# DLRM tower on raw Bass: new start-up split schedule, partly doubled z buffer, and MLP matmuls spread thinly over the next chunk's steps

A Trainium2 kernel in raw Bass, reviewed for correctness before it was run.

## The reference

~~~python
import numpy as np
import jax
import jax.numpy as jnp
def _softmax(x, axis=-1):
    return jax.nn.softmax(x, axis=axis)
def _gelu(x):
    return jax.nn.gelu(x, approximate=True)
def _silu(x):
    return jax.nn.silu(x)
def _sigmoid(x):
    return jax.nn.sigmoid(x)
def _layernorm(x, axis=-1, eps=1e-05):
    m = jnp.mean(x, axis=axis, keepdims=True)
    v = jnp.var(x, axis=axis, keepdims=True)
    return (x - m) / jnp.sqrt(v + eps)
def _scatter_add(tgt, idx, src, axis=0):
    return tgt.at[idx].add(src)
def _segment_sum(src, seg, n):
    return jax.ops.segment_sum(src, seg, n)
kernel_name = 'mk_dlrm_tower_d1_rec_r8_cf8154'
def setup_inputs(seed: int=0):
    np.random.seed(seed)
    _w = jnp.asarray
    def _rec_inputs():
        import jax
        import jax.numpy as jnp
        _tk = jax.random.key(seed)
        dense_ctx = jax.random.normal(jax.random.fold_in(_tk, 190), (2048, 16), jnp.float32)
        ids = jnp.stack([jax.random.randint(jax.random.fold_in(_tk, 200 + f), (2048,), 0, v, jnp.int32) for f, v in enumerate([1250, 1250, 125000, 125000, 125000, 1250, 1000, 125000, 12500, 12500, 1000, 1250, 125000, 1250, 12500, 1250, 12500, 12500, 1000, 1000, 1250, 1000, 125000, 12500, 12500, 1250, 1250, 1000, 1250, 12500, 1000, 1250, 12500, 1000, 1250, 12500, 1000, 12500, 1250, 1250])], axis=1)
        tbl_0 = 0.05 * jax.random.normal(jax.random.fold_in(_tk, 500 + 0), (1250, 32), jnp.float32)
        tbl_1 = 0.05 * jax.random.normal(jax.random.fold_in(_tk, 500 + 1), (1250, 32), jnp.float32)
        tbl_2 = 0.05 * jax.random.normal(jax.random.fold_in(_tk, 500 + 2), (125000, 32), jnp.float32)
        tbl_3 = 0.05 * jax.random.normal(jax.random.fold_in(_tk, 500 + 3), (125000, 32), jnp.float32)
        tbl_4 = 0.05 * jax.random.normal(jax.random.fold_in(_tk, 500 + 4), (125000, 32), jnp.float32)
        tbl_5 = 0.05 * jax.random.normal(jax.random.fold_in(_tk, 500 + 5), (1250, 32), jnp.float32)
        tbl_6 = 0.05 * jax.random.normal(jax.random.fold_in(_tk, 500 + 6), (1000, 32), jnp.float32)
        tbl_7 = 0.05 * jax.random.normal(jax.random.fold_in(_tk, 500 + 7), (125000, 32), jnp.float32)
        tbl_8 = 0.05 * jax.random.normal(jax.random.fold_in(_tk, 500 + 8), (12500, 32), jnp.float32)
        tbl_9 = 0.05 * jax.random.normal(jax.random.fold_in(_tk, 500 + 9), (12500, 32), jnp.float32)
        tbl_10 = 0.05 * jax.random.normal(jax.random.fold_in(_tk, 500 + 10), (1000, 32), jnp.float32)
        tbl_11 = 0.05 * jax.random.normal(jax.random.fold_in(_tk, 500 + 11), (1250, 32), jnp.float32)
        tbl_12 = 0.05 * jax.random.normal(jax.random.fold_in(_tk, 500 + 12), (125000, 32), jnp.float32)
        tbl_13 = 0.05 * jax.random.normal(jax.random.fold_in(_tk, 500 + 13), (1250, 32), jnp.float32)
        tbl_14 = 0.05 * jax.random.normal(jax.random.fold_in(_tk, 500 + 14), (12500, 32), jnp.float32)
        tbl_15 = 0.05 * jax.random.normal(jax.random.fold_in(_tk, 500 + 15), (1250, 32), jnp.float32)
        tbl_16 = 0.05 * jax.random.normal(jax.random.fold_in(_tk, 500 + 16), (12500, 32), jnp.float32)
        tbl_17 = 0.05 * jax.random.normal(jax.random.fold_in(_tk, 500 + 17), (12500, 32), jnp.float32)
        tbl_18 = 0.05 * jax.random.normal(jax.random.fold_in(_tk, 500 + 18), (1000, 32), jnp.float32)
        tbl_19 = 0.05 * jax.random.normal(jax.random.fold_in(_tk, 500 + 19), (1000, 32), jnp.float32)
        tbl_20 = 0.05 * jax.random.normal(jax.random.fold_in(_tk, 500 + 20), (1250, 32), jnp.float32)
        tbl_21 = 0.05 * jax.random.normal(jax.random.fold_in(_tk, 500 + 21), (1000, 32), jnp.float32)
        tbl_22 = 0.05 * jax.random.normal(jax.random.fold_in(_tk, 500 + 22), (125000, 32), jnp.float32)
        tbl_23 = 0.05 * jax.random.normal(jax.random.fold_in(_tk, 500 + 23), (12500, 32), jnp.float32)
        tbl_24 = 0.05 * jax.random.normal(jax.random.fold_in(_tk, 500 + 24), (12500, 32), jnp.float32)
        tbl_25 = 0.05 * jax.random.normal(jax.random.fold_in(_tk, 500 + 25), (1250, 32), jnp.float32)
        tbl_26 = 0.05 * jax.random.normal(jax.random.fold_in(_tk, 500 + 26), (1250, 32), jnp.float32)
        tbl_27 = 0.05 * jax.random.normal(jax.random.fold_in(_tk, 500 + 27), (1000, 32), jnp.float32)
        tbl_28 = 0.05 * jax.random.normal(jax.random.fold_in(_tk, 500 + 28), (1250, 32), jnp.float32)
        tbl_29 = 0.05 * jax.random.normal(jax.random.fold_in(_tk, 500 + 29), (12500, 32), jnp.float32)
        tbl_30 = 0.05 * jax.random.normal(jax.random.fold_in(_tk, 500 + 30), (1000, 32), jnp.float32)
        tbl_31 = 0.05 * jax.random.normal(jax.random.fold_in(_tk, 500 + 31), (1250, 32), jnp.float32)
        tbl_32 = 0.05 * jax.random.normal(jax.random.fold_in(_tk, 500 + 32), (12500, 32), jnp.float32)
        tbl_33 = 0.05 * jax.random.normal(jax.random.fold_in(_tk, 500 + 33), (1000, 32), jnp.float32)
        tbl_34 = 0.05 * jax.random.normal(jax.random.fold_in(_tk, 500 + 34), (1250, 32), jnp.float32)
        tbl_35 = 0.05 * jax.random.normal(jax.random.fold_in(_tk, 500 + 35), (12500, 32), jnp.float32)
        tbl_36 = 0.05 * jax.random.normal(jax.random.fold_in(_tk, 500 + 36), (1000, 32), jnp.float32)
        tbl_37 = 0.05 * jax.random.normal(jax.random.fold_in(_tk, 500 + 37), (12500, 32), jnp.float32)
        tbl_38 = 0.05 * jax.random.normal(jax.random.fold_in(_tk, 500 + 38), (1250, 32), jnp.float32)
        tbl_39 = 0.05 * jax.random.normal(jax.random.fold_in(_tk, 500 + 39), (1250, 32), jnp.float32)
        _rk = jax.random.fold_in(_tk, 7)
        W_top1 = 0.0354441 * jax.random.normal(jax.random.fold_in(_tk, 801), (796, 512), jnp.float32)
        W_top2 = 0.0441942 * jax.random.normal(jax.random.fold_in(_tk, 802), (512, 256), jnp.float32)
        W_top3 = 0.0625 * jax.random.normal(jax.random.fold_in(_tk, 803), (256, 1), jnp.float32)
        b_top1 = jnp.zeros((512,), jnp.float32)
        b_top2 = jnp.zeros((256,), jnp.float32)
        return (dense_ctx, ids, tbl_0, tbl_1, tbl_2, tbl_3, tbl_4, tbl_5, tbl_6, tbl_7, tbl_8, tbl_9, tbl_10, tbl_11, tbl_12, tbl_13, tbl_14, tbl_15, tbl_16, tbl_17, tbl_18, tbl_19, tbl_20, tbl_21, tbl_22, tbl_23, tbl_24, tbl_25, tbl_26, tbl_27, tbl_28, tbl_29, tbl_30, tbl_31, tbl_32, tbl_33, tbl_34, tbl_35, tbl_36, tbl_37, tbl_38, tbl_39, W_top1, b_top1, W_top2, b_top2, W_top3)
    dense_ctx, ids, tbl_0, tbl_1, tbl_2, tbl_3, tbl_4, tbl_5, tbl_6, tbl_7, tbl_8, tbl_9, tbl_10, tbl_11, tbl_12, tbl_13, tbl_14, tbl_15, tbl_16, tbl_17, tbl_18, tbl_19, tbl_20, tbl_21, tbl_22, tbl_23, tbl_24, tbl_25, tbl_26, tbl_27, tbl_28, tbl_29, tbl_30, tbl_31, tbl_32, tbl_33, tbl_34, tbl_35, tbl_36, tbl_37, tbl_38, tbl_39, W_top1, b_top1, W_top2, b_top2, W_top3 = _rec_inputs()
    def _L0_rec_setup():
        import jax, jax.numpy as jnp
        import numpy as np
        NUM_FIELDS = 40
        EMBED_DIM = 32
        BATCH = 512
        NUM_PAIRS = NUM_FIELDS * (NUM_FIELDS - 1) // 2
        key = jax.random.key(seed)
        k1, k2 = jax.random.split(key)
        inputs = jax.random.normal(k1, (BATCH, NUM_FIELDS, EMBED_DIM), dtype=jnp.float32)
        std = (2.0 / (EMBED_DIM + EMBED_DIM)) ** 0.5
        bilinear_matrices = jax.random.normal(k2, (NUM_PAIRS, EMBED_DIM, EMBED_DIM), dtype=jnp.float32) * std
        return {'inputs': inputs, 'bilinear_matrices': bilinear_matrices}
    _L0_rec_all = _L0_rec_setup()
    _L0_rec_in = {k: v for k, v in _L0_rec_all.items() if k in ('bilinear_matrices',)}
    del _L0_rec_all
    return {'dense_ctx': dense_ctx, 'ids': ids, 'tbl_0': tbl_0, 'tbl_1': tbl_1, 'tbl_2': tbl_2, 'tbl_3': tbl_3, 'tbl_4': tbl_4, 'tbl_5': tbl_5, 'tbl_6': tbl_6, 'tbl_7': tbl_7, 'tbl_8': tbl_8, 'tbl_9': tbl_9, 'tbl_10': tbl_10, 'tbl_11': tbl_11, 'tbl_12': tbl_12, 'tbl_13': tbl_13, 'tbl_14': tbl_14, 'tbl_15': tbl_15, 'tbl_16': tbl_16, 'tbl_17': tbl_17, 'tbl_18': tbl_18, 'tbl_19': tbl_19, 'tbl_20': tbl_20, 'tbl_21': tbl_21, 'tbl_22': tbl_22, 'tbl_23': tbl_23, 'tbl_24': tbl_24, 'tbl_25': tbl_25, 'tbl_26': tbl_26, 'tbl_27': tbl_27, 'tbl_28': tbl_28, 'tbl_29': tbl_29, 'tbl_30': tbl_30, 'tbl_31': tbl_31, 'tbl_32': tbl_32, 'tbl_33': tbl_33, 'tbl_34': tbl_34, 'tbl_35': tbl_35, 'tbl_36': tbl_36, 'tbl_37': tbl_37, 'tbl_38': tbl_38, 'tbl_39': tbl_39, 'W_top1': W_top1, 'b_top1': b_top1, 'W_top2': W_top2, 'b_top2': b_top2, 'W_top3': W_top3, 'L0_rec_bilinear_matrices': _L0_rec_in['bilinear_matrices']}
def reference(dense_ctx, ids, tbl_0, tbl_1, tbl_2, tbl_3, tbl_4, tbl_5, tbl_6, tbl_7, tbl_8, tbl_9, tbl_10, tbl_11, tbl_12, tbl_13, tbl_14, tbl_15, tbl_16, tbl_17, tbl_18, tbl_19, tbl_20, tbl_21, tbl_22, tbl_23, tbl_24, tbl_25, tbl_26, tbl_27, tbl_28, tbl_29, tbl_30, tbl_31, tbl_32, tbl_33, tbl_34, tbl_35, tbl_36, tbl_37, tbl_38, tbl_39, W_top1, b_top1, W_top2, b_top2, W_top3, L0_rec_bilinear_matrices):
    import jax
    import jax.numpy as jnp
    def _L0_rec_ref(inputs, bilinear_matrices):
        import jax, jax.numpy as jnp
        import numpy as np
        NUM_FIELDS = 40
        EMBED_DIM = 32
        BATCH = 512
        NUM_PAIRS = NUM_FIELDS * (NUM_FIELDS - 1) // 2
        num_fields = inputs.shape[1]
        iidx, jidx = jnp.triu_indices(num_fields, k=1)
        xi = inputs[:, iidx, :]
        xj = inputs[:, jidx, :]
        out = jnp.einsum('bpd,pde,bpe->bp', xi, bilinear_matrices, xj)
        return out
    e = jnp.stack([tbl_0[ids[:, 0]], tbl_1[ids[:, 1]], tbl_2[ids[:, 2]], tbl_3[ids[:, 3]], tbl_4[ids[:, 4]], tbl_5[ids[:, 5]], tbl_6[ids[:, 6]], tbl_7[ids[:, 7]], tbl_8[ids[:, 8]], tbl_9[ids[:, 9]], tbl_10[ids[:, 10]], tbl_11[ids[:, 11]], tbl_12[ids[:, 12]], tbl_13[ids[:, 13]], tbl_14[ids[:, 14]], tbl_15[ids[:, 15]], tbl_16[ids[:, 16]], tbl_17[ids[:, 17]], tbl_18[ids[:, 18]], tbl_19[ids[:, 19]], tbl_20[ids[:, 20]], tbl_21[ids[:, 21]], tbl_22[ids[:, 22]], tbl_23[ids[:, 23]], tbl_24[ids[:, 24]], tbl_25[ids[:, 25]], tbl_26[ids[:, 26]], tbl_27[ids[:, 27]], tbl_28[ids[:, 28]], tbl_29[ids[:, 29]], tbl_30[ids[:, 30]], tbl_31[ids[:, 31]], tbl_32[ids[:, 32]], tbl_33[ids[:, 33]], tbl_34[ids[:, 34]], tbl_35[ids[:, 35]], tbl_36[ids[:, 36]], tbl_37[ids[:, 37]], tbl_38[ids[:, 38]], tbl_39[ids[:, 39]]], axis=1)
    z = _L0_rec_ref(e, L0_rec_bilinear_matrices)
    z = z.reshape(z.shape[0], -1)
    h = jnp.concatenate([z, dense_ctx], axis=1)
    h = jnp.maximum(h @ W_top1 + b_top1, 0.0)
    h = jnp.maximum(h @ W_top2 + b_top2, 0.0)
    y = h @ W_top3
    return y
_drawn_inputs = setup_inputs
def setup_inputs(seed=0):
    import zlib
    import numpy as np
    out = dict(_drawn_inputs(seed))
    spreads = {'b_top1': (0.0, 0.1), 'b_top2': (0.0, 0.1)}
    factors = {'tbl_0': 3.523,
     'tbl_1': 3.296,
     'tbl_2': 3.39,
     'tbl_3': 2.961,
     'tbl_4': 3.248,
     'tbl_5': 3.002,
     'tbl_6': 3.388,
     'tbl_7': 3.264,
     'tbl_8': 3.118,
     'tbl_9': 2.999,
     'tbl_10': 3.266,
     'tbl_11': 3.539,
     'tbl_12': 3.04,
     'tbl_13': 3.287,
     'tbl_14': 3.173,
     'tbl_15': 3.406,
     'tbl_16': 3.178,
     'tbl_17': 3.125,
     'tbl_18': 3.519,
     'tbl_19': 3.349,
     'tbl_20': 3.12,
     'tbl_21': 3.326,
     'tbl_22': 3.273,
     'tbl_23': 3.024,
     'tbl_24': 3.395,
     'tbl_25': 3.437,
     'tbl_26': 3.175,
     'tbl_27': 3.374,
     'tbl_28': 3.236,
     'tbl_29': 3.235,
     'tbl_30': 3.187,
     'tbl_31': 2.984,
     'tbl_32': 3.305,
     'tbl_33': 3.318,
     'tbl_34': 3.321,
     'tbl_35': 3.104,
     'tbl_36': 3.52,
     'tbl_37': 3.415,
     'tbl_38': 3.388,
     'tbl_39': 3.098}
    for name, (base, spread) in spreads.items():
        noise = np.random.default_rng([zlib.crc32(name.encode()), seed]).standard_normal(out[name].shape)
        drawn = base * np.exp(spread * noise) if base else spread * noise
        out[name] = jnp.asarray(drawn.astype(out[name].dtype))
    for name, factor in factors.items():
        out[name] = (out[name] * factor).astype(out[name].dtype)
    return out
~~~

## The kernel before

This version passed the check below.

~~~python
from contextlib import ExitStack
import numpy as np
import concourse.bass as bass
from concourse import mybir
P = 128
BATCH = 2048
FIELDS = 40
EMB = 32
DENSE = 16
HID1 = 512
HID2 = 256
CHUNK = 256
BT = CHUNK // P
CHUNKS = BATCH // CHUNK
PER = P // EMB
BLOCKS = FIELDS // PER
BCOLS = BT * P
GROUPS = [(I, J) for J in range(BLOCKS) for I in range(J + 1)]
NG = len(GROUPS)
FIRST = [J * (J + 1) // 2 for J in range(BLOCKS)]
def members(g):
    I, J = GROUPS[g]
    return range(PER if I < J else PER - 1)
PAIRS = [(PER * I + a, PER * J + s) for g, (I, J) in enumerate(GROUPS) for a in members(g) for s in range(PER)
         if PER * I + a < PER * J + s]
PLACE = {pair: n for n, pair in enumerate(PAIRS)}
WCOLS = (1 + len(PAIRS)) * EMB
PIECE = 30
PIECES = len(PAIRS) // PIECE
RAW = PIECE * EMB
RAW_RING = 4
ZK = 8
ZT = (NG + ZK - 1) // ZK
H1T = HID1 // P
H2T = HID2 // P
E_RING = 5
USES = BLOCKS // E_RING
ROWS_PER_BLOCK = PER * BT
FULL = 16
LEAD = 2
PROD_RING = 3
ALU = mybir.AluOpType
ACT = mybir.ActivationFunctionType
F32 = mybir.dt.float32
F32R = mybir.dt.float32r
I32 = mybir.dt.int32
assert len(PAIRS) == PIECE * PIECES and NG % ZK == ZK - 1 and DENSE == 4 * PER and CHUNKS % 2 == 0
def tile_end(g, a):
    I, J = GROUPS[g]
    return (PLACE[PER * I + a, PER * J + PER - 1] + 2) * EMB
def pieces_of_tile(g, a):
    return (tile_end(g, a) - EMB - 1) // RAW + 1
SPLIT_FIRST = 8
SPLIT_AFTER = [0] * NG
SPLIT_AFTER[0] = SPLIT_AFTER[2] = 3
for g in range(3, NG):
    SPLIT_AFTER[g] = min(1, PIECES - SPLIT_FIRST - sum(SPLIT_AFTER))
SPLIT_BY = [SPLIT_FIRST + sum(SPLIT_AFTER[:g]) for g in range(NG)]
assert all(SPLIT_BY[g] >= pieces_of_tile(g, members(g)[-1]) for g in range(NG))
assert SPLIT_BY[-1] + SPLIT_AFTER[-1] == PIECES
def spread_step(J, half):
    return FIRST[J] + min(1 + half, J)
def turn_step(J):
    return max(FIRST[J] - LEAD, spread_step(J - 1, 1)) if J else 0
def tails_group(J):
    return max(FIRST[J] - 1, 0)
MLP_ITEMS = H1T + H2T + 1
MLP_DEPTH = [ZT] * H1T + [H1T] * H2T + [H2T]
MLP_UNITS = [(n, k) for n in range(MLP_ITEMS) for k in range(MLP_DEPTH[n])]
KEEP_FIRST = 2 * ZK
MLP_AT = {("turn", 0): 4, ("spread", 0, 0): 2, ("spread", 0, 1): 1, ("turn", 1): 3, ("spread", 1, 0): 2,
          ("spread", 1, 1): 2, ("turn", 2): 2, ("spread", 2, 1): 1, ("spread", 3, 1): 1}
for step in range(2, NG):
    if step < KEEP_FIRST and step not in (5, 8) or step > KEEP_FIRST and step % 2:
        MLP_AT["step", step] = min(1, (ZT * H1T if step < KEEP_FIRST else len(MLP_UNITS)) - sum(MLP_AT.values()))
def points():
    for step in range(NG):
        for J in range(BLOCKS):
            if turn_step(J) == step:
                yield "turn", J
            for half in range(2):
                if spread_step(J, half) == step:
                    yield "spread", J, half
        yield "step", step
MLP_PART = {}
given = 0
for point in points():
    MLP_PART[point] = MLP_UNITS[given:given + MLP_AT.get(point, 0)]
    given += MLP_AT.get(point, 0)
assert given == len(MLP_UNITS)
assert all(n >= H1T for step in range(KEEP_FIRST, NG) for n, k in MLP_PART["step", step])
def build_tower(nc, t_ids, tables, t_m, t_w1, t_w2, t_cols, t_dense, t_ident, t_pick, t_spread, t_out):
    with ExitStack() as ctx:
        def sb(name, shape, dt=F32):
            return ctx.enter_context(nc.sbuf_tensor(name, shape, dt))
        def sem(name):
            return ctx.enter_context(nc.semaphore(name))
        W = sb("W", [P, WCOLS], F32R)
        S = sb("S", [P, FIELDS - 1, CHUNK], F32R)
        X = sb("X", [P, BLOCKS, CHUNK])
        E = sb("E", [P, E_RING, BT, PER * EMB])
        HL = sb("HL", [P, 2, 2, CHUNK], F32R)
        prod = sb("prod", [P, PROD_RING, PER, CHUNK])
        z = sb("z", [P, ZT, CHUNK])
        stage = sb("stage", [P, ZT * HID1 + H1T * HID2])
        cols = sb("cols", [P, H1T + 2 * H2T])
        dense = sb("dense", [P, CHUNK])
        idx = [sb(f"idx{p}", [P, BT * FIELDS], I32) for p in range(2)]
        ident = sb("ident", [P, P])
        pick = sb("pick", [P, 2 * EMB - PER])
        spread = sb("spread", [P, PER, P], F32R)
        h1 = sb("h1", [P, H1T, CHUNK])
        h2 = sb("h2", [P, H2T, CHUNK])
        y = sb("y", [1, CHUNK])
        b1, b2, w3 = cols[:, 0:H1T], cols[:, H1T:H1T + H2T], cols[:, H1T + H2T:]
        w1 = stage[:, 0:ZT * HID1].rearrange("p (t h) -> p t h", t=ZT)
        w2 = stage[:, ZT * HID1:].rearrange("p (t h) -> p t h", t=H1T)
        raw = [stage[:, s * RAW:(s + 1) * RAW] for s in range(RAW_RING)]
        assert RAW_RING * RAW <= ZT * HID1 + H1T * HID2
        spread_raw = prod[:, 0, :, 0:P]
        t_ps = ctx.enter_context(nc.psum_tensor("t_ps", [P, 2, PER, CHUNK], F32))
        turn_ps = ctx.enter_context(nc.psum_tensor("turn_ps", [P, 2 * CHUNK], F32))
        z_ps = ctx.enter_context(nc.psum_tensor("z_ps", [P, 2, 2 * CHUNK], F32))
        mlp_ps = ctx.enter_context(nc.psum_tensor("mlp_ps", [P, 2 * CHUNK], F32))
        consts_in = sem("consts_in")
        mlp_in = sem("mlp_in")
        raw_in = [sem(f"raw_in{s}") for s in range(RAW_RING)]
        idx_in = [sem(f"idx_in{p}") for p in range(2)]
        dense_in = sem("dense_in")
        gathered = [sem(f"gathered{s}") for s in range(E_RING)]
        slot_taken = sem("slot_taken")
        y_out = sem("y_out")
        y_free = sem("y_free")
        spread_ready = sem("spread_ready")
        heads_split = sem("heads_split")
        weights_split = sem("weights_split")
        turned = sem("turned")
        spread_done = sem("spread_done")
        turn_free = sem("turn_free")
        tails = sem("tails")
        t_ready = sem("t_ready")
        mul_done = sem("mul_done")
        summed = sem("summed")
        z_kept = sem("z_kept")
        z_last = sem("z_last")
        mlp_ready = sem("mlp_ready")
        mlp_kept = sem("mlp_kept")
        block = ctx.enter_context(nc.Block())
        @block.sync
        def _(sp):
            def load_ids(c, par):
                sp.dma_start(idx[par][:, :], t_ids[c]).then_inc(idx_in[par], FULL)
            def load_piece(n):
                s = n % RAW_RING
                if n >= RAW_RING:
                    sp.wait_ge(weights_split, n - RAW_RING + 1)
                sp.dma_start(raw[s], t_m[:, n * RAW:(n + 1) * RAW]).then_inc(raw_in[s], FULL)
            def load_dense(c):
                sp.dma_start(dense[:, :], t_dense[c]).then_inc(dense_in, FULL)
            def store_y(c):
                sp.wait_ge(mlp_kept, (c + 1) * MLP_ITEMS)
                sp.dma_start(t_out[c], y[:, :]).then_inc(y_out, FULL)
                sp.wait_ge(y_out, (c + 1) * FULL)
                sp.sem_inc(y_free, 1)
            load_ids(0, 0)
            sp.sem_inc(y_free, 1)
            sp.dma_start(ident[:, :], t_ident).then_inc(consts_in, FULL)
            sp.dma_start(spread_raw, t_spread).then_inc(consts_in, FULL)
            for n in range(RAW_RING):
                load_piece(n)
            load_ids(1, 1)
            sp.dma_start(pick[:, :], t_pick).then_inc(consts_in, FULL)
            sp.dma_start(cols[:, :], t_cols).then_inc(consts_in, FULL)
            load_dense(0)
            for n in range(RAW_RING, PIECES):
                load_piece(n)
            sp.wait_ge(weights_split, PIECES)
            sp.dma_start(w1, t_w1.rearrange("(t p) h -> p t h", p=P)).then_inc(mlp_in, FULL)
            sp.dma_start(w2, t_w2.rearrange("(t p) h -> p t h", p=P)).then_inc(mlp_in, FULL)
            with sp.Fori(0, CHUNKS // 2 - 1) as pair:
                for par in range(2):
                    c = 2 * pair + par
                    sp.wait_ge(turned, (c + 1) * BLOCKS)
                    load_ids(c + 2, par)
                    sp.wait_ge(z_last, c + 1)
                    load_dense(c + 1)
                    store_y(c)
            sp.wait_ge(z_last, CHUNKS - 1)
            load_dense(CHUNKS - 1)
            store_y(CHUNKS - 2)
            store_y(CHUNKS - 1)
            sp.wait_ge(y_out, CHUNKS * FULL)
        @block.gpsimd
        def _(pool):
            def gather_chunk(c, par, first):
                for J in range(BLOCKS):
                    if not first or J >= E_RING:
                        pool.wait_ge(turned, c * BLOCKS + J - E_RING + 1)
                        pool.sem_inc(slot_taken, 1)
                    for bt in range(BT):
                        for s in range(PER):
                            f = J * PER + s
                            pool.indirect_dma_start(
                                out=E[:, J % E_RING, bt, s * EMB:(s + 1) * EMB], out_offset=None,
                                in_=tables[f],
                                in_offset=bass.IndirectOffsetOnAxis(
                                    ap=idx[par][:, bt * FIELDS + f:bt * FIELDS + f + 1], axis=0),
                            ).then_inc(gathered[J % E_RING], FULL)
            for par in range(2):
                pool.wait_ge(idx_in[par], FULL)
                gather_chunk(par, par, par == 0)
            with pool.Fori(1, CHUNKS // 2) as pair:
                for par in range(2):
                    pool.wait_ge(idx_in[par], (pair + 1) * FULL)
                    pool.sem_inc(slot_taken, 1)
                    gather_chunk(2 * pair + par, par, False)
        @block.tensor
        def _(pe):
            def turn(c, J, first):
                pe.wait_ge(gathered[J % E_RING], (c * USES + J // E_RING + 1) * ROWS_PER_BLOCK * FULL)
                if not first or J > 0:
                    pe.wait_ge(turn_free, c * 3 * BLOCKS + 3 * J)
                for bt in range(BT):
                    last = pe.transpose(turn_ps[:, bt * P:(bt + 1) * P], E[:, J % E_RING, bt, :], ident[:, :])
                last.then_inc(turned, 1)
            def spread_half(c, J, half):
                if half == 0:
                    pe.wait_ge(tails, c * BLOCKS + J + 1)
                pe.wait_ge(turn_free, c * 3 * BLOCKS + 3 * J + 1 + half)
                for n in range(2):
                    last = pe.matmul(turn_ps[:, n * CHUNK:(n + 1) * CHUNK], spread[:, 2 * half + n, :],
                                     HL[:, J % 2, half, :], start=True, stop=True)
                last.then_inc(spread_done, 1)
            def transform(c, g, first):
                I, J = GROUPS[g]
                if g >= 2:
                    pe.wait_ge(mul_done, c * NG + g - 1)
                if I == J:
                    pe.wait_ge(turn_free, c * 3 * BLOCKS + 3 * J + 3)
                if first:
                    pe.wait_ge(weights_split, pieces_of_tile(g, members(g)[-1]))
                for a in members(g):
                    end = tile_end(g, a)
                    last = pe.matmul(t_ps[:, g % 2, a, :], W[:, end - P:end], S[:, PER * I + a, :],
                                     start=True, stop=True)
                last.then_inc(t_ready, 1)
            def sum_pairs(c, g):
                T, k = g // ZK, g % ZK
                pe.wait_ge(mul_done, c * NG + g + 1)
                if k == 0 and T >= 2:
                    pe.wait_ge(z_kept, c * (ZT - 1) + T - 1)
                for a in members(g):
                    peers = [h for h in range(T * ZK, min((T + 1) * ZK, NG)) if a in members(h)]
                    last = pe.matmul(z_ps[a * EMB:(a + 1) * EMB, T % 2, 0:CHUNK],
                                     pick[:, EMB - PER - PER * k:2 * EMB - PER - PER * k],
                                     prod[:, g % PROD_RING, a, :], start=(g == peers[0]), stop=(g == peers[-1]))
                last.then_inc(summed, 1)
            def mlp_matmul(done, n, k):
                if n == 0 and k == 0:
                    pe.wait_ge(mlp_in, 2 * FULL)
                    pe.wait_ge(z_kept, done * (ZT - 1))
                if n == 0 and k == ZT - 1:
                    pe.wait_ge(z_last, done)
                if n > 0 and k == 0:
                    pe.wait_ge(mlp_kept, (done - 1) * MLP_ITEMS + n)
                if n < H1T:
                    out, weights, x = mlp_ps[:, 0:CHUNK], w1[:, k, n * P:(n + 1) * P], z[:, k, :]
                elif n < H1T + H2T:
                    m = n - H1T
                    out, weights, x = mlp_ps[:, 0:CHUNK], w2[:, k, m * P:(m + 1) * P], h1[:, k, :]
                else:
                    out, weights, x = mlp_ps[0:1, 0:CHUNK], w3[:, k:k + 1], h2[:, k, :]
                last = pe.matmul(out, weights, x, start=(k == 0), stop=(k == MLP_DEPTH[n] - 1))
                if k == MLP_DEPTH[n] - 1:
                    last.then_inc(mlp_ready, 1)
            def mlp_after(c, first, *point):
                if not first:
                    for n, k in MLP_PART[point]:
                        mlp_matmul(c, n, k)
            def chunk(c, first):
                for step in range(NG + 2):
                    for J in range(BLOCKS):
                        if turn_step(J) == step:
                            turn(c, J, first)
                            mlp_after(c, first, "turn", J)
                        for half in range(2):
                            if spread_step(J, half) == step:
                                spread_half(c, J, half)
                                mlp_after(c, first, "spread", J, half)
                    if step < NG:
                        transform(c, step, first)
                    if step >= 2:
                        sum_pairs(c, step - 2)
                    if step < NG:
                        mlp_after(c, first, "step", step)
            pe.wait_ge(consts_in, 4 * FULL)
            pe.wait_ge(spread_ready, 1)
            chunk(0, True)
            with pe.Fori(1, CHUNKS) as c:
                chunk(c, False)
            for n, k in MLP_UNITS:
                mlp_matmul(CHUNKS, n, k)
        @block.scalar
        def _(act):
            def split_heads(n):
                s = n % RAW_RING
                act.wait_ge(raw_in[s], (n // RAW_RING + 1) * FULL)
                nc.scalar.activation(W[:, EMB + n * RAW:EMB + (n + 1) * RAW], raw[s], ACT.Copy).then_inc(heads_split, 1)
            def keep_turned(c, J):
                src = turn_ps[:, 0:CHUNK]
                act.wait_ge(turned, c * BLOCKS + J + 1)
                nc.scalar.activation(X[:, J, :], src, ACT.Copy)
                nc.scalar.activation(HL[0:P // 2, J % 2, 0, :], src[0:P // 2, :], ACT.Copy)
                nc.scalar.activation(HL[P // 2:P, J % 2, 1, :], src[P // 2:P, :], ACT.Copy).then_inc(turn_free, 1)
            def keep_spread(c, J, half):
                f = J * PER + 2 * half
                kept = min(f + 2, FIELDS - 1) - f
                act.wait_ge(spread_done, c * 2 * BLOCKS + 2 * J + half + 1)
                nc.scalar.activation(S[:, f:f + kept, :], turn_ps[:, 0:kept * CHUNK].rearrange(
                    "p (f b) -> p f b", f=kept), ACT.Copy).then_inc(turn_free, 1)
            def keep_z(c, T):
                act.wait_ge(summed, c * NG + (T + 1) * ZK)
                nc.scalar.activation(z[:, T, :], z_ps[:, T % 2, 0:CHUNK], ACT.Copy).then_inc(z_kept, 1)
            def keep_mlp(done, n):
                act.wait_ge(mlp_ready, (done - 1) * MLP_ITEMS + n + 1)
                if n < H1T:
                    out = nc.scalar.activation(h1[:, n, :], mlp_ps[:, 0:CHUNK], ACT.Relu, bias=b1[:, n:n + 1])
                elif n < H1T + H2T:
                    m = n - H1T
                    out = nc.scalar.activation(h2[:, m, :], mlp_ps[:, 0:CHUNK], ACT.Relu, bias=b2[:, m:m + 1])
                else:
                    act.wait_ge(y_free, done)
                    out = nc.scalar.activation(y[:, :], mlp_ps[0:1, 0:CHUNK], ACT.Copy)
                out.then_inc(mlp_kept, 1)
            def keep_mlp_after(c, first, *point):
                if not first:
                    for n, k in MLP_PART[point]:
                        if k == MLP_DEPTH[n] - 1:
                            keep_mlp(c, n)
            def chunk(c, first):
                for step in range(NG + 2):
                    for J in range(BLOCKS):
                        if turn_step(J) == step:
                            keep_turned(c, J)
                            keep_mlp_after(c, first, "turn", J)
                        for half in range(2):
                            if spread_step(J, half) == step:
                                keep_spread(c, J, half)
                                keep_mlp_after(c, first, "spread", J, half)
                    if step >= 2 and (step - 2) % ZK == ZK - 1 and step - 2 >= ZK:
                        keep_z(c, (step - 2) // ZK)
                    if step == KEEP_FIRST:
                        keep_z(c, 0)
                    if step < NG:
                        keep_mlp_after(c, first, "step", step)
                        if first:
                            for n in range(SPLIT_BY[step], SPLIT_BY[step] + SPLIT_AFTER[step]):
                                split_heads(n)
            act.wait_ge(consts_in, 4 * FULL)
            nc.scalar.activation(spread[:, :, :], spread_raw, ACT.Copy).then_inc(spread_ready, 1)
            for n in range(SPLIT_FIRST):
                split_heads(n)
            chunk(0, True)
            with act.Fori(1, CHUNKS) as c:
                chunk(c, False)
            for n in range(MLP_ITEMS):
                keep_mlp(CHUNKS, n)
        @block.vector
        def _(dve):
            def split_tails(n):
                part = slice(EMB + n * RAW, EMB + (n + 1) * RAW)
                dve.wait_ge(heads_split, n + 1)
                nc.vector.tensor_tensor(W[P // 2:P, part], raw[n % RAW_RING][P // 2:P, :], W[P // 2:P, part].bitcast(F32),
                                        ALU.subtract).then_inc(weights_split, 1)
            def take_tails(c, J):
                dve.wait_ge(turn_free, c * 3 * BLOCKS + 3 * J + 1)
                low, high = slice(0, P // 2), slice(P // 2, P)
                nc.vector.tensor_tensor(HL[high, J % 2, 0, :], X[low, J, :], HL[low, J % 2, 0, :].bitcast(F32),
                                        ALU.subtract)
                nc.vector.tensor_tensor(HL[low, J % 2, 1, :], X[high, J, :], HL[high, J % 2, 1, :].bitcast(F32),
                                        ALU.subtract).then_inc(tails, 1)
            def multiply(c, g):
                J, n = GROUPS[g][1], len(members(g))
                dve.wait_ge(t_ready, c * NG + g + 1)
                if g >= PROD_RING:
                    dve.wait_ge(summed, c * NG + g - PROD_RING + 1)
                nc.vector.tensor_tensor(prod[:, g % PROD_RING, 0:n, :], t_ps[:, g % 2, 0:n, :],
                                        X[:, J, :].unsqueeze(1).broadcast_to([P, n, CHUNK]),
                                        ALU.mult).then_inc(mul_done, 1)
            def chunk(c, first):
                for g in range(NG):
                    for J in range(BLOCKS):
                        if tails_group(J) == g:
                            take_tails(c, J)
                    multiply(c, g)
                    if first:
                        for n in range(SPLIT_BY[g], SPLIT_BY[g] + SPLIT_AFTER[g]):
                            split_tails(n)
                dve.wait_ge(summed, (c + 1) * NG)
                dve.wait_ge(dense_in, (c + 1) * FULL)
                nc.vector.tensor_tensor(z[:, ZT - 1, :], z_ps[:, (ZT - 1) % 2, 0:CHUNK], dense[:, :],
                                        ALU.add).then_inc(z_last, 1)
            nc.vector.memset(W[:, 0:EMB].bitcast(F32), 0.0)
            for n in range(SPLIT_FIRST):
                split_tails(n)
            chunk(0, True)
            with dve.Fori(1, CHUNKS) as c:
                chunk(c, False)
def pair_index(i, j):
    return i * FIELDS - i * (i + 1) // 2 + j - i - 1
def laid_out(inputs):
    ids = np.asarray(inputs["ids"]).reshape(CHUNKS, BT, P, FIELDS).transpose(0, 2, 1, 3)
    arrays = {"ids": np.ascontiguousarray(ids.reshape(CHUNKS, P, BT * FIELDS))}
    for f in range(FIELDS):
        arrays[f"tbl_{f}"] = np.ascontiguousarray(inputs[f"tbl_{f}"])
    M = np.asarray(inputs["L0_rec_bilinear_matrices"])
    W1 = np.asarray(inputs["W_top1"])
    pairs = FIELDS * (FIELDS - 1) // 2
    m = np.stack([M[pair_index(i, j)] for i, j in PAIRS], axis=1)
    w1 = np.zeros((ZT * P, HID1), W1.dtype)
    for g, (I, J) in enumerate(GROUPS):
        for a in members(g):
            for s in range(PER):
                if PER * I + a < PER * J + s:
                    w1[g // ZK * P + EMB * a + PER * (g % ZK) + s] = W1[pair_index(PER * I + a, PER * J + s)]
    x = np.asarray(inputs["dense_ctx"])
    dense = np.zeros((CHUNKS, P, CHUNK), x.dtype)
    for r in range(DENSE):
        row = EMB * (r // PER) + PER * (NG % ZK) + r % PER
        w1[(ZT - 1) * P + row] = W1[pairs + r]
        dense[:, row, :] = x[:, r].reshape(CHUNKS, CHUNK)
    arrays["m"] = np.concatenate([m.reshape(EMB, len(PAIRS) * EMB)] * PER)
    arrays["w1"] = w1
    arrays["dense"] = dense
    arrays["w2"] = np.ascontiguousarray(inputs["W_top2"])
    arrays["cols"] = np.concatenate([np.asarray(inputs[key]).reshape(-1, P) for key in ("b_top1", "b_top2", "W_top3")]).T.copy()
    arrays["ident"] = np.eye(P, dtype=np.float32)
    pick = np.zeros((P, 2 * EMB - PER), np.float32)
    spread = np.zeros((P, PER, P), np.float32)
    for r in range(P):
        pick[r, EMB - PER + r // EMB] = 1
        quadrant, row = divmod(r, EMB)
        for s in range(PER):
            if quadrant % 2 == s % 2:
                head = (quadrant < 2) == (s < 2)
                for q in (0, 2) if head else (1, 3):
                    spread[r, s, q * EMB + row] = 1
    arrays["pick"] = pick
    arrays["spread"] = spread
    return arrays
def kernel(**inputs):
    import concourse.bacc as bacc
    from concourse.bass_utils import run_bass_kernel_spmd
    nc = bacc.Bacc("TRN2", target_bir_lowering=False, num_devices=1)
    arrays = laid_out(inputs)
    ap = {name: nc.dram_tensor(f"in_{name}", a.shape, mybir.dt.from_np(a.dtype), kind="ExternalInput").ap()
          for name, a in arrays.items()}
    out = nc.dram_tensor("out_y", (CHUNKS, 1, CHUNK), F32, kind="ExternalOutput").ap()
    build_tower(nc, ap["ids"], [ap[f"tbl_{f}"] for f in range(FIELDS)], ap["m"], ap["w1"], ap["w2"],
                ap["cols"], ap["dense"], ap["ident"], ap["pick"], ap["spread"], out)
    result = run_bass_kernel_spmd(nc, [{f"in_{name}": a for name, a in arrays.items()}], core_ids=[0])
    return np.asarray(result.results[0]["out_y"]).reshape(BATCH, 1)
~~~

## The change

The change shortens start-up by loading all constants first and splitting only four weight pieces before chunk 0 begins, with the other 22 spread over its early steps. It gives the first three z tiles two homes selected by chunk parity, so that `keep_z` can run as soon as a tile is summed while the previous chunk's first layer still reads its own copy. With that freedom 24 of the 38 MLP matmuls of the previous chunk are paced at one per odd step, and the other 14 stand at turn and spread points. The chunk loops are unrolled by two so that parity is a build-time constant.

~~~diff
--- before.py
+++ after.py
@@ -49,13 +49,14 @@
     I, J = GROUPS[g]
     return (PLACE[PER * I + a, PER * J + PER - 1] + 2) * EMB
 def pieces_of_tile(g, a):
     return (tile_end(g, a) - EMB - 1) // RAW + 1
-SPLIT_FIRST = 8
+SPLIT_FIRST = 4
 SPLIT_AFTER = [0] * NG
-SPLIT_AFTER[0] = SPLIT_AFTER[2] = 3
-for g in range(3, NG):
-    SPLIT_AFTER[g] = min(1, PIECES - SPLIT_FIRST - sum(SPLIT_AFTER))
+for g, pieces in ((0, 3), (2, 4), (3, 1), (4, 1), (5, 3), (9, 2)):
+    SPLIT_AFTER[g] = pieces
+for g in range(6, NG):
+    SPLIT_AFTER[g] = SPLIT_AFTER[g] or min(1, PIECES - SPLIT_FIRST - sum(SPLIT_AFTER))
 SPLIT_BY = [SPLIT_FIRST + sum(SPLIT_AFTER[:g]) for g in range(NG)]
 assert all(SPLIT_BY[g] >= pieces_of_tile(g, members(g)[-1]) for g in range(NG))
 assert SPLIT_BY[-1] + SPLIT_AFTER[-1] == PIECES
 def spread_step(J, half):
@@ -63,17 +64,20 @@
 def turn_step(J):
     return max(FIRST[J] - LEAD, spread_step(J - 1, 1)) if J else 0
 def tails_group(J):
     return max(FIRST[J] - 1, 0)
+Z_TWICE = 3
+def z_place(T, par):
+    return T + Z_TWICE * par if T < Z_TWICE else T + Z_TWICE
+def keep_step(T):
+    return min((T + 1) * ZK, NG) + 1
 MLP_ITEMS = H1T + H2T + 1
 MLP_DEPTH = [ZT] * H1T + [H1T] * H2T + [H2T]
 MLP_UNITS = [(n, k) for n in range(MLP_ITEMS) for k in range(MLP_DEPTH[n])]
-KEEP_FIRST = 2 * ZK
-MLP_AT = {("turn", 0): 4, ("spread", 0, 0): 2, ("spread", 0, 1): 1, ("turn", 1): 3, ("spread", 1, 0): 2,
-          ("spread", 1, 1): 2, ("turn", 2): 2, ("spread", 2, 1): 1, ("spread", 3, 1): 1}
-for step in range(2, NG):
-    if step < KEEP_FIRST and step not in (5, 8) or step > KEEP_FIRST and step % 2:
-        MLP_AT["step", step] = min(1, (ZT * H1T if step < KEEP_FIRST else len(MLP_UNITS)) - sum(MLP_AT.values()))
+MLP_AT = {("turn", 0): 4, ("spread", 0, 0): 2, ("spread", 0, 1): 1, ("turn", 1): 2, ("spread", 1, 0): 2,
+          ("spread", 1, 1): 2, ("turn", 2): 1}
+for step in range(3, NG, 2):
+    MLP_AT["step", step] = min(1, len(MLP_UNITS) - sum(MLP_AT.values()))
 def points():
     for step in range(NG):
         for J in range(BLOCKS):
             if turn_step(J) == step:
@@ -87,9 +91,9 @@
 for point in points():
     MLP_PART[point] = MLP_UNITS[given:given + MLP_AT.get(point, 0)]
     given += MLP_AT.get(point, 0)
 assert given == len(MLP_UNITS)
-assert all(n >= H1T for step in range(KEEP_FIRST, NG) for n, k in MLP_PART["step", step])
+assert all(n >= H1T for step in range(keep_step(Z_TWICE), NG) for n, k in MLP_PART["step", step])
 def build_tower(nc, t_ids, tables, t_m, t_w1, t_w2, t_cols, t_dense, t_ident, t_pick, t_spread, t_out):
     with ExitStack() as ctx:
         def sb(name, shape, dt=F32):
             return ctx.enter_context(nc.sbuf_tensor(name, shape, dt))
@@ -100,9 +104,9 @@
         X = sb("X", [P, BLOCKS, CHUNK])
         E = sb("E", [P, E_RING, BT, PER * EMB])
         HL = sb("HL", [P, 2, 2, CHUNK], F32R)
         prod = sb("prod", [P, PROD_RING, PER, CHUNK])
-        z = sb("z", [P, ZT, CHUNK])
+        z = sb("z", [P, ZT + Z_TWICE, CHUNK])
         stage = sb("stage", [P, ZT * HID1 + H1T * HID2])
         cols = sb("cols", [P, H1T + 2 * H2T])
         dense = sb("dense", [P, CHUNK])
         idx = [sb(f"idx{p}", [P, BT * FIELDS], I32) for p in range(2)]
@@ -162,16 +166,16 @@
                 sp.dma_start(t_out[c], y[:, :]).then_inc(y_out, FULL)
                 sp.wait_ge(y_out, (c + 1) * FULL)
                 sp.sem_inc(y_free, 1)
             load_ids(0, 0)
+            sp.dma_start(spread_raw, t_spread).then_inc(consts_in, FULL)
+            sp.dma_start(ident[:, :], t_ident).then_inc(consts_in, FULL)
+            sp.dma_start(pick[:, :], t_pick).then_inc(consts_in, FULL)
+            sp.dma_start(cols[:, :], t_cols).then_inc(consts_in, FULL)
             sp.sem_inc(y_free, 1)
-            sp.dma_start(ident[:, :], t_ident).then_inc(consts_in, FULL)
-            sp.dma_start(spread_raw, t_spread).then_inc(consts_in, FULL)
             for n in range(RAW_RING):
                 load_piece(n)
             load_ids(1, 1)
-            sp.dma_start(pick[:, :], t_pick).then_inc(consts_in, FULL)
-            sp.dma_start(cols[:, :], t_cols).then_inc(consts_in, FULL)
             load_dense(0)
             for n in range(RAW_RING, PIECES):
                 load_piece(n)
             sp.wait_ge(weights_split, PIECES)
@@ -254,53 +258,55 @@
                     last = pe.matmul(z_ps[a * EMB:(a + 1) * EMB, T % 2, 0:CHUNK],
                                      pick[:, EMB - PER - PER * k:2 * EMB - PER - PER * k],
                                      prod[:, g % PROD_RING, a, :], start=(g == peers[0]), stop=(g == peers[-1]))
                 last.then_inc(summed, 1)
-            def mlp_matmul(done, n, k):
+            def mlp_matmul(done, par, n, k):
                 if n == 0 and k == 0:
                     pe.wait_ge(mlp_in, 2 * FULL)
                     pe.wait_ge(z_kept, done * (ZT - 1))
                 if n == 0 and k == ZT - 1:
                     pe.wait_ge(z_last, done)
                 if n > 0 and k == 0:
                     pe.wait_ge(mlp_kept, (done - 1) * MLP_ITEMS + n)
                 if n < H1T:
-                    out, weights, x = mlp_ps[:, 0:CHUNK], w1[:, k, n * P:(n + 1) * P], z[:, k, :]
+                    out, weights, x = mlp_ps[:, 0:CHUNK], w1[:, k, n * P:(n + 1) * P], z[:, z_place(k, par), :]
                 elif n < H1T + H2T:
                     m = n - H1T
                     out, weights, x = mlp_ps[:, 0:CHUNK], w2[:, k, m * P:(m + 1) * P], h1[:, k, :]
                 else:
                     out, weights, x = mlp_ps[0:1, 0:CHUNK], w3[:, k:k + 1], h2[:, k, :]
                 last = pe.matmul(out, weights, x, start=(k == 0), stop=(k == MLP_DEPTH[n] - 1))
                 if k == MLP_DEPTH[n] - 1:
                     last.then_inc(mlp_ready, 1)
-            def mlp_after(c, first, *point):
+            def mlp_after(c, par, first, *point):
                 if not first:
                     for n, k in MLP_PART[point]:
-                        mlp_matmul(c, n, k)
-            def chunk(c, first):
+                        mlp_matmul(c, 1 - par, n, k)
+            def chunk(c, par, first):
                 for step in range(NG + 2):
                     for J in range(BLOCKS):
                         if turn_step(J) == step:
                             turn(c, J, first)
-                            mlp_after(c, first, "turn", J)
+                            mlp_after(c, par, first, "turn", J)
                         for half in range(2):
                             if spread_step(J, half) == step:
                                 spread_half(c, J, half)
-                                mlp_after(c, first, "spread", J, half)
+                                mlp_after(c, par, first, "spread", J, half)
                     if step < NG:
                         transform(c, step, first)
                     if step >= 2:
                         sum_pairs(c, step - 2)
                     if step < NG:
-                        mlp_after(c, first, "step", step)
+                        mlp_after(c, par, first, "step", step)
             pe.wait_ge(consts_in, 4 * FULL)
             pe.wait_ge(spread_ready, 1)
-            chunk(0, True)
-            with pe.Fori(1, CHUNKS) as c:
-                chunk(c, False)
+            chunk(0, 0, True)
+            with pe.Fori(0, CHUNKS // 2 - 1) as pair:
+                chunk(2 * pair + 1, 1, False)
+                chunk(2 * pair + 2, 0, False)
+            chunk(CHUNKS - 1, 1, False)
             for n, k in MLP_UNITS:
-                mlp_matmul(CHUNKS, n, k)
+                mlp_matmul(CHUNKS, (CHUNKS - 1) % 2, n, k)
         @block.scalar
         def _(act):
             def split_heads(n):
                 s = n % RAW_RING
@@ -317,11 +323,11 @@
                 kept = min(f + 2, FIELDS - 1) - f
                 act.wait_ge(spread_done, c * 2 * BLOCKS + 2 * J + half + 1)
                 nc.scalar.activation(S[:, f:f + kept, :], turn_ps[:, 0:kept * CHUNK].rearrange(
                     "p (f b) -> p f b", f=kept), ACT.Copy).then_inc(turn_free, 1)
-            def keep_z(c, T):
+            def keep_z(c, par, T):
                 act.wait_ge(summed, c * NG + (T + 1) * ZK)
-                nc.scalar.activation(z[:, T, :], z_ps[:, T % 2, 0:CHUNK], ACT.Copy).then_inc(z_kept, 1)
+                nc.scalar.activation(z[:, z_place(T, par), :], z_ps[:, T % 2, 0:CHUNK], ACT.Copy).then_inc(z_kept, 1)
             def keep_mlp(done, n):
                 act.wait_ge(mlp_ready, (done - 1) * MLP_ITEMS + n + 1)
                 if n < H1T:
                     out = nc.scalar.activation(h1[:, n, :], mlp_ps[:, 0:CHUNK], ACT.Relu, bias=b1[:, n:n + 1])
@@ -336,9 +342,9 @@
                 if not first:
                     for n, k in MLP_PART[point]:
                         if k == MLP_DEPTH[n] - 1:
                             keep_mlp(c, n)
-            def chunk(c, first):
+            def chunk(c, par, first):
                 for step in range(NG + 2):
                     for J in range(BLOCKS):
                         if turn_step(J) == step:
                             keep_turned(c, J)
@@ -346,12 +352,11 @@
                         for half in range(2):
                             if spread_step(J, half) == step:
                                 keep_spread(c, J, half)
                                 keep_mlp_after(c, first, "spread", J, half)
-                    if step >= 2 and (step - 2) % ZK == ZK - 1 and step - 2 >= ZK:
-                        keep_z(c, (step - 2) // ZK)
-                    if step == KEEP_FIRST:
-                        keep_z(c, 0)
+                    for T in range(ZT - 1):
+                        if keep_step(T) == step:
+                            keep_z(c, par, T)
                     if step < NG:
                         keep_mlp_after(c, first, "step", step)
                         if first:
                             for n in range(SPLIT_BY[step], SPLIT_BY[step] + SPLIT_AFTER[step]):
@@ -359,11 +364,13 @@
             act.wait_ge(consts_in, 4 * FULL)
             nc.scalar.activation(spread[:, :, :], spread_raw, ACT.Copy).then_inc(spread_ready, 1)
             for n in range(SPLIT_FIRST):
                 split_heads(n)
-            chunk(0, True)
-            with act.Fori(1, CHUNKS) as c:
-                chunk(c, False)
+            chunk(0, 0, True)
+            with act.Fori(0, CHUNKS // 2 - 1) as pair:
+                chunk(2 * pair + 1, 1, False)
+                chunk(2 * pair + 2, 0, False)
+            chunk(CHUNKS - 1, 1, False)
             for n in range(MLP_ITEMS):
                 keep_mlp(CHUNKS, n)
         @block.vector
         def _(dve):
@@ -386,9 +393,9 @@
                     dve.wait_ge(summed, c * NG + g - PROD_RING + 1)
                 nc.vector.tensor_tensor(prod[:, g % PROD_RING, 0:n, :], t_ps[:, g % 2, 0:n, :],
                                         X[:, J, :].unsqueeze(1).broadcast_to([P, n, CHUNK]),
                                         ALU.mult).then_inc(mul_done, 1)
-            def chunk(c, first):
+            def chunk(c, par, first):
                 for g in range(NG):
                     for J in range(BLOCKS):
                         if tails_group(J) == g:
                             take_tails(c, J)
@@ -397,16 +404,18 @@
                         for n in range(SPLIT_BY[g], SPLIT_BY[g] + SPLIT_AFTER[g]):
                             split_tails(n)
                 dve.wait_ge(summed, (c + 1) * NG)
                 dve.wait_ge(dense_in, (c + 1) * FULL)
-                nc.vector.tensor_tensor(z[:, ZT - 1, :], z_ps[:, (ZT - 1) % 2, 0:CHUNK], dense[:, :],
+                nc.vector.tensor_tensor(z[:, z_place(ZT - 1, par), :], z_ps[:, (ZT - 1) % 2, 0:CHUNK], dense[:, :],
                                         ALU.add).then_inc(z_last, 1)
             nc.vector.memset(W[:, 0:EMB].bitcast(F32), 0.0)
             for n in range(SPLIT_FIRST):
                 split_tails(n)
-            chunk(0, True)
-            with dve.Fori(1, CHUNKS) as c:
-                chunk(c, False)
+            chunk(0, 0, True)
+            with dve.Fori(0, CHUNKS // 2 - 1) as pair:
+                chunk(2 * pair + 1, 1, False)
+                chunk(2 * pair + 2, 0, False)
+            chunk(CHUNKS - 1, 1, False)
 def pair_index(i, j):
     return i * FIELDS - i * (i + 1) // 2 + j - i - 1
 def laid_out(inputs):
     ids = np.asarray(inputs["ids"]).reshape(CHUNKS, BT, P, FIELDS).transpose(0, 2, 1, 3)
~~~

## The check

The check is the build for the chip, then a run in the instruction-level simulator with its race detector on. The run must end, and the outputs must be finite and agree with the reference within bounds. The ways it can end:

A. it passes
B. a data race: two accesses to the same memory (SBUF, PSUM or DRAM) that nothing orders, a PSUM bank conflict among them
C. a semaphore race: a wait that different increments can meet, or an increment or clear that is not ordered with a wait and can change what the wait sees
D. deadlock or hang: instructions wait on each other for ever, whether the build finds the cycle, the simulator stops, or the run times out
E. NaN or inf turns up in an output or on the way
F. wrong values: finite, but they differ from the reference by more than the check allows
G. a read of memory that was never written or still holds another tile's data, or an access out of bounds
H. the build refuses the kernel: no space, an operand or instruction that the hardware rules do not allow, or a check of the builder such as low-precision accumulation
I. the chip stops the program with an error

## The review, before the run

**Split schedule.** `SPLIT_BY` becomes 4, 7, 7, 11, 12, 13, 16, 17, 18, 19, 21, 22, 23, 24, 25, then 26 from group 15. The requirement is ceil(pairs so far / 30): 1, 1, 1, 2, 2, 3, 3, 4 and so on, so both asserts hold. Head n needs `raw` slot n % 4, hence tail n-4. At step 2 heads 7 to 10 need tails 3 to 6, all issued by group 0. At step 5 head 15 needs tail 11 (group 3). At step 9 head 20 needs tail 16 (group 6). ACT always waits on an earlier DVE group, so there is no cycle.

**Constants.** Four DMAs raise `consts_in` to 64, and both PE and ACT wait for `4 * FULL`. The reordering is safe.

**z buffer.** Places are 0-2 or 3-5 for T<3 and 6-9 for T≥3, and the tile has 10. Chunk c writes parity `par` while PE reads `1 - par`. The next write to a parity is at step 9 of the following chunk, after its last read at step 21, through `summed` and PE order. Single-buffered T=3 is written at step 33, after the last layer-1 unit at step 29. T=6 is written after all 55 sums. Safe.

**Loops.** Chunk 0, then pairs (1,2), (3,4), (5,6), then 7; the epilogue reads parity 1. Counts match.

**z_ps.** T≥2 waits for `z_kept`. Tiles 0 and 1 of a new chunk are covered by the `z_kept` and `z_last` waits at MLP units 0 and 6, both in step 0. Safe.

**h1, h2, y.** `mlp_kept` waits for n>0, `mlp_ready`, and `y_free` still order these.

**SBUF.** The tensors sum to about 211,984 bytes per partition. The Trainium skill's SBUF page gives about 208 KiB usable (212,992 bytes), so it fits with about 1 KB left. PSUM uses exactly 8 banks.

**mlp_ps: the place that deserves the least trust.** It is one bank used by all seven MLP items. PE writes it, and ACT reads it in `keep_mlp`. For n>0 the reuse is guarded by `pe.wait_ge(mlp_kept, (done - 1) * MLP_ITEMS + n)`. For n=0, k=0 the guard is only `pe.wait_ge(z_kept, done * (ZT - 1))`. That must imply that the previous round's item 6 has already been read out.

In the old schedule the last unit fell at step 35, so `keep_mlp(6)` preceded `keep_z(5)` at step 49 on ACT, and `z_kept` covered it.

In the new schedule 14 units go to the turn and spread points, and units 14 to 37 go to steps 3, 5, ..., 49. Unit 37 (n=6, k=1) lands at step 49. `keep_step(5)` is min(48, 55)+1 = 49 as well. Within that step ACT runs `keep_z(c, par, T)` first and `keep_mlp_after(c, first, "step", step)` second. So `z_kept` reaches its final count before ACT reads `mlp_ps[0:1, 0:CHUNK]` into `y`.

Other orderings for the next chunk's first MLP matmul:
- `turn(c, 0)` waits `turn_free >= 30c`, last raised by `keep_spread(9, 1)` at step 47, which is too early.
- The remaining transforms and sums wait on DVE, on earlier `z_kept` values or, in the last transform, on that same `turn_free` count.
- `gathered` for that chunk depends on ids loaded before the relevant `store_y`.
- `mlp_kept` at (done-1)*7 is waited on only by SP's `store_y`.
- The first PE wait that depends on later ACT work is `tails` in `spread_half`, after the four units placed at `("turn", 0)`.

So ACT's item-6 read in chunk 1 and PE's `start` write of item 0 in chunk 2 touch the same bank with nothing between them. This repeats every chunk and in the epilogue. In time they sit several steps apart, so values would probably be right, but a detector that follows semaphores should report it. The Trainium skill's PSUM page says such a PE write and ACT read must be guarded by semaphore per bank.

**Numerics.** Arithmetic and accumulation order are unchanged.

Chances: A 9%, B 83%, C 2%, D 2%, E 0.5%, F 1%, G 0.5%, H 1.5%, I 0.5%.

Forecast: B

## The result

The version failed with a data race.

~~~text
PsumBankConflict: PSUM bank conflict (core 0): PE WRITE(mlp_ps) and the earlier Activation READ(mlp_ps) both use PSUM bank 7, partitions 0-31, and nothing orders them: the earlier instruction is Activation instruction #146 and engine PE is only synchronized with Activation instructions through #145. Two engines may not access one 2048-byte PSUM bank within the same 32-partition quadrant at the same time, reads included and whether or not their bytes overlap (here partitions 0-0 on Activation and 0-127 on PE): the bank is one single-ported RAM per partition and the hardware does not arbitrate. On trn2 the NEFF runs to completion and NRT reports TRAINIUM_NC_ERROR_TYPE_PSUM_COLLISION (NRT_EXEC_COMPLETED_WITH_ERR, code 1004), a colliding read can return corrupted data and a colliding Activation or DVE write is mostly dropped; measured for every pairing of a PE write, an Activation read or write and a DVE read or write in one block, clean across quadrants and across banks. Order the two with a semaphore wait, or put them on different banks. (neuron-cc's scheduler fences such pairs, in a pass concourse does not run; Tile serializes the accesses to each PSUM bank.)
Prior Instruction I-4988 : ACT Activation wait:S[y_free]>=R[Activation_tmp_4784] out=[dt.float32@y_set:[[256, 1], [1, 256]]] in=[dt.float32@mlp_ps_set:[[512, 1], [1, 256]], 0, 1, 0] func=ActivationFunctionType.Copy  update:S[mlp_kept]++1
Current Instruction I-2962 :  PE Matmult wait:S[z_kept]>=R[PE_tmp_2959] out=[dt.float32@mlp_ps_set:[[512, 128], [1, 256]]] in=[dt.float32@z_set+768:[[2560, 128], [1, 256]], dt.float32@stage_set:[[4608, 128], [1, 128]]] start_tensor_calc=True stop_tensor_calc=False tile_size=(128, 128) tile_position=(0, 0) 
~~~

## The repair

A later version passed the same check. Against the failing version:

~~~diff
--- before.py
+++ after.py
@@ -297,6 +297,8 @@
                         sum_pairs(c, step - 2)
                     if step < NG:
                         mlp_after(c, par, first, "step", step)
+                if not first:
+                    pe.wait_ge(mlp_kept, c * MLP_ITEMS)
             pe.wait_ge(consts_in, 4 * FULL)
             pe.wait_ge(spread_ready, 1)
             chunk(0, 0, True)
~~~

## Why

**The fault.** `mlp_ps` is a single PSUM bank that all seven MLP items take in turn. PE writes it in `mlp_matmul` and ACT empties it in `keep_mlp`.

For n > 0, PE waits directly for the previous item's read with `pe.wait_ge(mlp_kept, (done - 1) * MLP_ITEMS + n)`. For n = 0, k = 0 the only wait that speaks of ACT is `pe.wait_ge(z_kept, done * (ZT - 1))`. It protects `mlp_ps` only if ACT reads item 6 of the previous round before it makes the last `z_kept` increment of the chunk.

**Before the change that order held.** The old `MLP_AT` placed 18 units on turn and spread points, 10 on steps 2 to 13, and the last 10 on the odd steps 17 to 35. `keep_mlp` for item 6 thus came at step 35. `keep_z` for T = 5 came at step 49, so the last `z_kept` implied the read.

**The new pacing removes it.** The new table puts 14 of the 38 units on turn and spread points and one on each odd step from 3. The other 24 end at step 3 + 2·23 = 49. `keep_step(5)` is min(48, 55) + 1 = 49 too. Inside that step ACT calls `keep_z(c, par, T)` first and `keep_mlp_after(c, first, "step", step)` second. The last `z_kept` is now one instruction too early.

**The message agrees by count.** Before chunk 1, ACT issues 1 spread copy, 26 heads, 30 turned copies, 20 spread keeps and 6 z keeps, which is 83. Chunk 1 adds 30 + 20 + 6 + 6 before item 6, reaching 145, whose last is `keep_z` for T = 5. Item 6 is the 146th.

The tool says PE is synchronised through #145 and the read is #146. The PE operand `z_set+768` is place 3, which is `z_place(0, 1)`. That is the first unit issued in chunk 2, with done = 2 and a `z_kept` wait for 12.

No other path covers it. The `turn_free` wait in `turn(c, 0)` was last raised at step 47. The `tails` wait in `spread_half` comes after the four units at `("turn", 0)`.

**The repair.** The two added lines make PE wait at the end of each non-first chunk: `pe.wait_ge(mlp_kept, c * MLP_ITEMS)`. Chunk c runs the items of done = c, so c·7 is exactly the count after ACT has read item 6. It stands before the next chunk's item 0 on every trip, and before the epilogue, because `chunk(CHUNKS - 1, 1, False)` also ends with it.

This is a real ordering on the semaphore that the read itself increments, so it cures the fault. The repaired version passed.

The repair touches nothing else. The doubled `z`, `z_place`, the new split schedule, the regrouped constant loads and the loops unrolled by two all remain in the passing version, and so does the new `MLP_AT`; what the failing version lacked was the wait. `keep_z` for T = 5 stands at step 49 in both schedules; `MLP_AT` is what moved.

The same wait placed in the `n == 0 and k == 0` branch, with count `(done - 1) * MLP_ITEMS`, should order the pair equally and let the next chunk's first turn go ahead. That was not run.

**Not settled.** The message reports one conflict, so the repeats at later chunk boundaries and in the epilogue follow from the code only. How close in time the two accesses come was not shown, nor what the repair costs.

## On a chip

It could do harm: the Trainium skill's page "PSUM — Partial Sum Buffer" says that a PE write and a ScalarE read overlapping on one bank and quadrant raise `PSUM_COLLISION` and can return wrong data, and a PE write that lands before a late read would replace the y row by the code itself. In usual timing the read at step 49 probably finishes before the next chunk's first MLP matmul, but nothing guarantees it, and no chip run is shown.

## The review in hindsight

The forecast was right and named the very pair the tool reported. The deciding step was to ask what the only guard for item 0 must imply: "That must imply that the previous round's item 6 has already been read out." The review then placed both ACT instructions by number, unit 37 at step 49 and `keep_step(5)` at 49, and read the order of the two calls inside that step. It also compared this with step 35 in the old schedule, which showed that a guard left unchanged had lost its meaning.

It closed the other possible orderings one at a time: `turn_free`, `gathered`, `tails`, and `mlp_kept` on SP. Without that, an indirect order could have excused the pair. Its safe findings on `z`, the splits and the constants are consistent with the repair, which leaves them untouched.

## What to carry to other kernels

When a change moves work to other steps, list each buffer whose reuse is guarded by a semaphore that belongs to something else, here `mlp_ps` guarded by `z_kept`. Such a guard needs the consumer's read to be ordered before that increment, here by the engine's own program order, so work out both positions again, down to the order of calls inside one step. Check the first item of each round separately from the rest, since its guard is often a different one. The direct form is to wait on the semaphore that the read of the buffer itself increments.
